# A change to a kernel

A Trainium2 kernel in raw Bass. Each change is traced through the code before it is run; then its result is given, and at the end why.

## The inputs

From the reference program:

~~~python
kernel_name = 'mk_hybrid_d2_jaxref_r8_2f9783'
~~~

The reference program's inputs, by name, type and shape:

~~~text
L0_attn_a_x: float32 [4, 512, 128]
L0_attn_a_w_qkv: float32 [128, 384]
L0_attn_a_w_proj: float32 [128, 128]
L0_attn_a_q_gamma: float32 [8]
L0_attn_a_q_beta: float32 [8]
L0_attn_a_k_gamma: float32 [8]
L0_attn_a_k_beta: float32 [8]
L0_attn_b_W_dq: float32 [128, 32]
L0_attn_b_W_uq: float32 [32, 128]
L0_attn_b_W_dkv: float32 [128, 32]
L0_attn_b_W_uk: float32 [32, 128]
L0_attn_b_W_uv: float32 [32, 128]
L0_attn_b_W_o: float32 [128, 128]
L0_ffn_Wqkv: float32 [6, 128, 3072]
L0_ffn_q_scale: float32 [6, 64]
L0_ffn_k_scale: float32 [6, 64]
L0_ffn_Wo: float32 [6, 1024, 128]
L0_ffn_ln_g: float32 [6, 128]
L0_ffn_ln_b: float32 [6, 128]
L0_ffn_W1: float32 [6, 128, 682]
L0_ffn_b1: float32 [6, 682]
L0_ffn_W2: float32 [6, 341, 128]
L0_ffn_b2: float32 [6, 128]
L1_attn_a_w_qkv: float32 [128, 384]
L1_attn_a_proj_matrix: float32 [16, 8, 32]
L1_attn_a_w_out: float32 [128, 128]
L1_attn_a_b_out: float32 [128]
L1_attn_b_w_qkv: float32 [3, 16, 8, 128]
L1_attn_b_w_o: float32 [128, 128]
L1_ffn_w_gate: int32 [384, 128]
L1_ffn_w_up: int32 [384, 128]
L1_ffn_w_down: int32 [128, 384]
~~~

## The kernel

This version passes the check below. Parts that the changes do not touch are left out, as marked.

~~~python
import numpy as np
from contextlib import ExitStack
import concourse.bass as bass
from concourse import mybir
from concourse.alu_op_type import AluOpType as ALU
F32 = mybir.dt.float32
BF16 = mybir.dt.bfloat16
I32 = mybir.dt.int32
ACT = mybir.ActivationFunctionType
AX = mybir.AxisListType
P = 128
BATCH, SEQ = 4, 512
TOK = BATCH * SEQ
EPS = 1e-5
DEPTH, HEADS, HD, WIN = 6, 16, 64, 32
INNER = HEADS * HD
QKV = 3 * INNER
FF = int(P * 4 * 2 / 3)
FF_ROWS = [min(P, FF - P * j) for j in range(3)]
TB = SEQ // P
KEYS = 2 * WIN
NEG = -1e30
SH, SD = 16, 8
SG = SH // 4
NORM_SCALE = 2.0 ** 16
AHEAD = 80
class Events:
    def __init__(self, sem, counted, name):
        self.sem, self.counted, self.name = sem, counted, name
        self.start = counted.get(name, 0)
    def at(self, n):
        return n + self.start
    def past(self, n):
        self.start += n
        self.counted[self.name] = self.counted.get(self.name, 0) + n
    def leave(self, n):
        self.counted[self.name] = self.counted.get(self.name, 0) + n
class Counts:
    def __init__(self, eng, turn, per_turn):
        self.eng, self.turn, self.per_turn, self.bases, self.ahead = eng, turn, per_turn, {}, 0
    def next(self):
        after = Counts(self.eng, self.turn, self.per_turn)
        after.bases, after.ahead = self.bases, self.ahead + 1
        return after
    def wait(self, e, n):
        k = self.per_turn[e]
        if k not in self.bases:
            base = self.turn * k
            self.bases[k] = base if isinstance(base, int) else self.eng.snap(base)
        self.eng.wait_ge(e.sem, self.bases[k] + (e.start + n + self.ahead * k))
# ... lines 51 to 83 left out
class Core:
    def __init__(self, nc, ctx, d):
# ... lines 86 to 94 left out
        self.ps = ctx.enter_context(nc.psum_tensor("ps", [P, 8, 512], F32))
        self.sems, self.counted = {}, {}
        self.arena = -(-nc.sbuf_base // 32) * 32
    def sb(self, ctx, name, shape, dt=F32):
        self.names += 1
        return ctx.enter_context(self.nc.sbuf_tensor(f"{name}_{self.names}", shape, dt))
    def events(self, *names):
        for n in names:
            if n not in self.sems:
                self.sems[n] = self.ctx.enter_context(self.nc.semaphore(n))
        got = [Events(self.sems[n], self.counted, n) for n in names]
        return got[0] if len(got) == 1 else got
    def region(self, start, size):
        at = [start]
        def place(name, shape, dt=F32):
            bytes_ = int(np.prod(shape[1:])) * (2 if dt == BF16 else 4)
            self.names += 1
            tile = self.nc.alloc_sbuf_tensor_at(f"{name}_{self.names}", shape, dt, offset=self.arena + at[0])
            at[0] += -(-bytes_ // 32) * 32
            assert at[0] <= start + size, (name, at[0] - start - size)
            return tile
        return place
EARLY, LATE = (0, 68160), (68160, 126976)
class Stage:
    def __init__(self, sync, gpsimd, tensor, scalar, vector):
        self.programs = {"sync": sync, "gpsimd": gpsimd, "tensor": tensor, "scalar": scalar, "vector": vector}
def weave(eng, name, stages, joins):
    now, taken = stages[0].programs[name](eng), 0
    for after, (start, pace) in zip(stages[1:], joins):
# ... lines 124 to 133 left out
def run(core, stages, joins=()):
    with core.nc.Block() as block:
        block.sync(lambda eng: weave(eng, "sync", stages, joins))
        block.gpsimd(lambda eng: weave(eng, "gpsimd", stages, joins))
        block.tensor(lambda eng: weave(eng, "tensor", stages, joins))
        block.scalar(lambda eng: weave(eng, "scalar", stages, joins))
        block.vector(lambda eng: weave(eng, "vector", stages, joins))
EPS_COL, LN_UP_COL = 0, 1
# ... lines 142 to 148 left out
        def _(sp):
            sp.dma_start(core.ident[:, :], d["identity"]).then_inc(loaded_id.sem, 16)
            sp.dma_start(xt[:, :, :], d["L0_attn_a_x"].rearrange("b (t p) c -> p (b t) c", p=P)).then_inc(loaded.sem, 16)
        @block.gpsimd
        def _(pool):
            pool.memset(core.mean_w[:, :], 1.0 / P).then_inc(made.sem, 1)
            pool.memset(core.small[:, EPS_COL:EPS_COL + 1], EPS).then_inc(made.sem, 1)
            pool.memset(core.small[:, LN_UP_COL:LN_UP_COL + 1], float(8.0 * np.log(2.0))).then_inc(made.sem, 1)
        @block.tensor
        def _(pe):
            pe.wait_ge(loaded_id.sem, 16)
            pe.wait_ge(loaded.sem, 16)
            for k in range(TOK // P):
                bank = k // 4 % 4
                last = pe.transpose(core.ps[:, bank, k % 4 * P:k % 4 * P + P], xt[:, k, :], core.ident[:, :])
                if k % 4 == 3:
                    last.then_inc(turned.sem, 1)
        @block.vector
        def _(dve):
            dve.wait_ge(loaded_id.sem, 16)
            dve.tensor_copy(core.ident16[:, :], core.ident[:, :])
            for b in range(BATCH):
                dve.wait_ge(turned.sem, b + 1)
                dve.tensor_copy(core.x[:, b * SEQ:(b + 1) * SEQ], core.ps[:, b, :]).then_inc(moved.sem, 1)
# ... lines 173 to 179 left out
        def _(pe):
            for k in range(TOK // P):
                last = pe.transpose(core.ps[:, k // 4, k % 4 * P:k % 4 * P + P], core.x[:, k * P:k * P + P], core.ident[:, :])
                if k % 4 == 3:
                    last.then_inc(turned.sem, 1)
        @block.vector
        def _(dve):
            for b in range(BATCH):
                dve.wait_ge(turned.sem, b + 1)
                dve.tensor_copy(yt[:, b * TB:b * TB + TB, :], core.ps[:, b, :].rearrange("p (t c) -> p t c", t=TB)).then_inc(moved.sem, 1)
        @block.sync
        def _(sp):
            for b in range(BATCH):
                sp.wait_ge(moved.sem, b + 1)
                sp.dma_start(d["out"][b].rearrange("(t p) c -> p t c", p=P), yt[:, b * TB:b * TB + TB, :]).then_inc(stored.sem, 16)
            sp.wait_ge(stored.sem, 16 * BATCH)
def normalise(core, add_z):
    nc, x, z, ps = core.nc, core.x, core.z, core.ps
# ... lines 198 to 206 left out
        def _(pe):
            for b in range(BATCH):
                if add_z:
                    pe.wait_ge(added.sem, added.at(b + 1))
                pe.matmul(ps[:, b, :], core.mean_w[:, :], x[:, cols[b]], start=True, stop=True).then_inc(mean.sem, 1)
            for b in range(BATCH):
                pe.wait_ge(squared.sem, squared.at(b + 1))
                pe.matmul(ps[:, 4 + b, :], core.mean_w[:, :], q[:, cols[b]], start=True, stop=True).then_inc(var.sem, 1)
        @block.vector
        def _(dve):
            if add_z:
                for b in range(BATCH):
                    dve.tensor_tensor(x[:, cols[b]], x[:, cols[b]], z[:, cols[b]], ALU.add).then_inc(added.sem, 1)
            for b in range(BATCH):
                if add_z:
                    dve.wait_ge(added.sem, added.at(b + 1))
                dve.wait_ge(mean.sem, mean.at(b + 1))
                dve.tensor_tensor(c[:, cols[b]], x[:, cols[b]], ps[:, b, :], ALU.subtract).then_inc(centred.sem, 1)
            for b in range(BATCH):
                dve.wait_ge(rstd.sem, rstd.at(b + 1))
                dve.tensor_tensor(z[:, cols[b]], c[:, cols[b]], r[:, cols[b]], ALU.mult).then_inc(done.sem, 1)
        @block.scalar
        def _(act):
            act.preload_act_table_set("natural_log_exp_and_others")
            for b in range(BATCH):
                act.wait_ge(centred.sem, centred.at(b + 1))
                act.activation(q[:, cols[b]], c[:, cols[b]], ACT.Square).then_inc(squared.sem, 1)
            for b in range(BATCH):
                act.wait_ge(var.sem, var.at(b + 1))
                act.activation(r[:, cols[b]], ps[:, 4 + b, :], ACT.Ln, bias=core.small[:, EPS_COL:EPS_COL + 1]).then_inc(ln.sem, 1)
            for b in range(BATCH):
                act.wait_ge(ln.sem, ln.at(b + 1))
                act.activation(r[:, cols[b]], r[:, cols[b]], ACT.Exp, scale=-0.5).then_inc(rstd.sem, 1)
# ... lines 240 to 243 left out
def add_z_to_x(core):
    nc, x, z = core.nc, core.x, core.z
    with nc.Block() as block:
        @block.vector
        def _(dve):
            dve.tensor_tensor(x[:, :], x[:, :], z[:, :], ALU.add)
STEPS_A_TURN = 2 * TB
TURNS = DEPTH * BATCH
STEPS = TURNS * STEPS_A_TURN
WINDOWS = SEQ // WIN
FF_AT = [P * j for j in range(3)]
PRE = 18
LN_AT = {0: -17, 1: -14, 2: -11, 3: 4}
def local_block(core, attention):
    nc, d, x, z, ps = core.nc, core.d, core.x, core.z, core.ps
# ... lines 259 to 274 left out
    LAG_TR, LAG_S, LAG_PN, LAG_AV = 1, 2, 3, 4
    N_STEPS = STEPS + 12
    PJ, TQ, TK, SB, VP, PO, FB = ps[:, 0:2, :], ps[:, 2, :], ps[:, 3, :], ps[:, 4, :], ps[:, 5, :], ps[:, 6, :], ps[:, 7, :]
    FF_LOADS_A_LAYER = 3
    def item(k, lag):
        m = k - lag
        return m if 0 <= m < STEPS else None
    def row_of(turn):
        return slice(turn % BATCH * SEQ, turn % BATCH * SEQ + SEQ)
    def ff_turn(k, at):
        turn, s = divmod(k - at, STEPS_A_TURN)
        return turn - 1 if s == 0 and 0 <= turn - 1 < TURNS else None
    early, late = core.region(*EARLY), core.region(*LATE)
    wq0, wvo0 = early("wq", [P, 2 * INNER]), early("wvo", [P, 4, 4 * P])
    scales = early("scales", [P, DEPTH, 2, 2, 2, HD // 2])
    base = early("base", [P, 2, TB, 2 * HD])
    rope0 = early("rope", [P, 2, TB, 2 * HD])
# ... lines 292 to 304 left out
    w2 = late("w2", [P, 2, 3, P])
    ffc = late("ffc", [P, 9, DEPTH])
    ffb = late("ffb", [P, 2, 2, 3])
    ssq = late("ssq", [P, 2, 16])
# ... lines 309 to 324 left out
    def ln_batch(k, lag):
        return next((b for b, at in LN_AT.items() if at == k - lag), None)
    def ln_bank(b):
        return ps[:, attention.row_bank if b < 3 else 7, :]
    def ln_tiles(b):
        return (sq[:, 0, :], sq[:, 1, :], sq[:, 1, :]) if b < 3 else (fc[:, :], fq[:, :], fq[:, :])
    def cols_of(b):
        return slice(b * SEQ, b * SEQ + SEQ)
    def sync(sp):
        def load_ff(l):
            w2d = d["L0_ffn_W2"][l]
            sp.dma_start(w1[:, l % 2, :], d["L0_ffn_W1"][l]).then_inc(ld_ff[l % 2].sem, 16)
            sp.dma_start(w2[:, l % 2, 0:2, :], w2d[0:2 * P, :].rearrange("(k p) c -> p k c", p=P)).then_inc(ld_ff[l % 2].sem, 16)
            sp.dma_start(w2[0:FF_ROWS[2], l % 2, 2, :], w2d[2 * P:FF, :]).then_inc(ld_ff[l % 2].sem, 16)
        def load_wq(l):
            sp.dma_start(wq[l % 2][:, :], d["L0_ffn_Wqkv"][l, :, 0:2 * INNER]).then_inc(ld_wq[l % 2].sem, 16)
        def load_wvo(l):
            sp.dma_start(wvo[l % 2][:, :, :], core.wvo[l].rearrange("p (j c) -> p j c", j=4)).then_inc(ld_wvo[l % 2].sem, 16)
        for k in range(-PRE, N_STEPS):
            if k == -PRE:
# ... lines 345 to 348 left out
                for s, name in enumerate(("L0_ffn_q_scale", "L0_ffn_k_scale")):
                    by_half = d[name].rearrange("l (e c) -> l e c", e=2)
                    for e in range(2):
                        half = by_half[:, e, :][None, :, :].to_broadcast([P, DEPTH, HD // 2])
                        sp.dma_start(scales[:, :, 0, s, e, :], half).then_inc(ld_tables.sem, 16)
                        sp.dma_start(scales[:, :, 1, s, 1 - e, :], half).then_inc(ld_tables.sem, 16)
# ... lines 355 to 366 left out
            l += 1
            if s == 0 and 1 <= l < DEPTH:
                if l >= 2:
                    sp.wait_ge(pj_ready.sem, pj_ready.at((l - 1) * BATCH * STEPS_A_TURN))
# ... lines 371 to 373 left out
                load_wvo(l)
            if s == 12 and 1 <= l < DEPTH:
                if l >= 2:
                    sp.wait_ge(w2_ready.sem, w2_ready.at((l - 1) * BATCH))
# ... lines 378 to 380 left out
        def shifted_row(turn):
            par = turn % 2
            col = turn % BATCH * SEQ
            pool.tensor_copy(xs[0:64, par, :], z[0:64, col:col + SEQ])
            pool.tensor_copy(xs[64:P, par, 1:SEQ], z[64:P, col:col + SEQ - 1]).then_inc(xs_done.sem, 1)
# ... lines 386 to 438 left out
        def values(n):
            turn, v = divmod(n, WINDOWS)
            l = turn // BATCH
            if n % (BATCH * WINDOWS) == 0:
                pe.wait_ge(ld_wvo[l % 2].sem, ld_wvo[l % 2].at(16 * (l // 2 + 1)))
            if n:
                pe.wait_ge(v_kept.sem, v_kept.at(n))
            for j in range(4):
                last = pe.matmul(VP[32 * j:32 * j + 32, :], xs[:, turn % 2, v * WIN:v * WIN + WIN], wvo[l % 2][:, j, :], start=True, stop=True)
            last.then_inc(vp_ready.sem, 1)
        def gate(a, j):
            l = a // BATCH
            at = FF + FF_AT[j]
            pe.matmul(FB[0:FF_ROWS[j], :], w1[:, l % 2, at:at + FF_ROWS[j]], fh[:, :], start=True, stop=True).then_inc(gate_ready.sem, 1)
        def value(a, j):
            l = a // BATCH
            at = FF_AT[j]
            pe.matmul(FB[0:FF_ROWS[j], :], w1[:, l % 2, at:at + FF_ROWS[j]], fh[:, :], start=True, stop=True).then_inc(value_ready.sem, 1)
# ... lines 457 to 589 left out
        def keep_values(n):
            turn, v = divmod(n, WINDOWS)
            act.wait_ge(vp_ready.sem, vp_ready.at(n + 1))
            if turn:
                last_use = min(2 * ((v + 1) // TB) + 1, STEPS_A_TURN - 1)
                act.wait_ge(av_ready.sem, av_ready.at((turn - 1) * STEPS_A_TURN + last_use + 1))
            act.activation(vs[:, v, :, :].rearrange("p u c -> p (u c)"), VP, ACT.Copy).then_inc(v_kept.sem, 1)
        def keep_gate(a, j):
            rows = FF_ROWS[j]
            l = a // BATCH
            act.wait_ge(bias_done.sem, bias_done.at(2 * l + 2))
            act.wait_ge(gate_ready.sem, gate_ready.at(3 * a + j + 1))
            act.activation(graw[0:rows, j, :], FB[0:rows, :], ACT.Identity, bias=ffb[0:rows, l % 2, 1, j:j + 1]).then_inc(gate_kept.sem, 1)
# ... lines 603 to 676 left out
        def tables(l):
            for kind in range(2):
                dve.tensor_tensor(rope[l % 2][:, kind, :, :], base[:, kind, :, :],
                                  scales[:, l, kind, :, :, :].rearrange("p s e c -> p (s e c)")[:, None, :].to_broadcast([P, TB, 2 * HD]), ALU.mult).then_inc(tables_done.sem, 1)
        def product(a, j):
            rows, l = FF_ROWS[j], a // BATCH
            dve.wait_ge(value_ready.sem, value_ready.at(3 * a + j + 1))
            dve.wait_ge(gelu_done.sem, gelu_done.at(a + 1))
            dve.scalar_tensor_tensor(fm[0:rows, j, :], FB[0:rows, :], ffb[0:rows, l % 2, 0, j:j + 1], gl[0:rows, j, :], ALU.add, ALU.mult).then_inc(fm_done.sem, 1)
# ... lines 686 to 789 left out
    for e in (zt_ready, mean_ready, var_ready, w2_ready, z_kept, fsq_done, fln_done, frs_done, gelu_done,
              z_attn, fc_done, fh_done, z_ffn, xs_done, fs_done):
        e.leave(TURNS)
    bias_mm.leave(DEPTH)
    bias_done.leave(2 * DEPTH)
    for e in (l_mean, l_centred, l_squared, l_var, l_ln, l_rstd, l_z):
        e.leave(BATCH)
    for e in (gate_ready, value_ready, gate_kept, fm_done):
        e.leave(3 * TURNS)
    tables_done.leave(1 + 2 * DEPTH)
    cleared.leave(3)
    ld_tables.leave(16 * 11)
    ld_ffc.leave(16 * 9)
    for par in range(2):
        ld_wq[par].leave(16 * DEPTH // 2)
        ld_wvo[par].leave(16 * DEPTH // 2)
        ld_ff[par].leave(16 * FF_LOADS_A_LAYER * DEPTH // 2)
    def early_free(eng):
        eng.wait_ge(vp_ready.sem, vp_ready.at(TURNS * WINDOWS))
        eng.wait_ge(rope_done.sem, rope_done.at(STEPS))
        eng.wait_ge(ss_done.sem, ss_done.at(STEPS))
        eng.wait_ge(band_set.sem, band_set.at(STEPS - 1))
    def turns_free(eng):
        eng.wait_ge(tk_ready.sem, tk_ready.at(STEPS))
    def attention_free(eng):
        eng.wait_ge(av_ready.sem, av_ready.at(STEPS))
    def z_final(eng, b):
        eng.wait_ge(z_ffn.sem, z_ffn.at(TURNS - BATCH + b + 1))
# ... lines 818 to 820 left out
def swiglu(core, first):
    nc, d, x, z, ps = core.nc, core.d, core.x, core.z, core.ps
    ld_w, floated, scaled, turned, kept = core.events("sw_ld", "sw_floated", "sw_scaled", "sw_turned", "sw_kept")
    gate_mm, up_mm, y_mm, silu_done, h_done, added = core.events("sw_gate", "sw_up", "sw_y", "sw_silu", "sw_h", "sw_added")
    T = 3
# ... lines 826 to 828 left out
        core.sw = core.region(sum(LATE) - size, size)("sw", [P, 3, T, P])
# ... lines 830 to 836 left out
            def _(sp):
                sp.dma_start(wi[:, 0, :, :], d["L1_ffn_w_gate"].rearrange("(t p) c -> p t c", p=P)).then_inc(ld_w.sem, 16)
                sp.dma_start(wi[:, 1, :, :], d["L1_ffn_w_up"].rearrange("(t p) c -> p t c", p=P)).then_inc(ld_w.sem, 16)
                sp.dma_start(wi[:, 2, :, :], d["L1_ffn_w_down"].rearrange("p (t c) -> p t c", c=P)).then_inc(ld_w.sem, 16)
            @block.vector
            def _(dve):
                dve.wait_ge(ld_w.sem, 48)
                dve.tensor_copy(wf[:, :, :, :], wi[:, :, :, :]).then_inc(floated.sem, 1)
                dve.wait_ge(floated.sem, 1)
                dve.tensor_scalar(wf[:, :, :, :], wf[:, :, :, :], float(np.float32(1.0 / 127.0)), None, ALU.mult).then_inc(scaled.sem, 1)
                for k in range(3):
                    dve.wait_ge(turned.sem, k + 1)
                    dve.tensor_copy(w[:, k, :, :], ps[:, k, 0:T * P].rearrange("p (t c) -> p t c", t=T)).then_inc(kept.sem, 1)
            @block.tensor
            def _(pe):
                pe.wait_ge(scaled.sem, 1)
                for k in range(3):
                    for t in range(T):
                        last = pe.transpose(ps[:, k, t * P:t * P + P], wf[:, k, t, :], core.ident[:, :])
                    last.then_inc(turned.sem, 1)
# ... lines 857 to 863 left out
        def _(pe):
            for e in (gate_mm, up_mm, y_mm):
                pe.sem_inc(e.sem, AHEAD)
            with pe.Fori(0, BATCH) as b:
                turn = Counts(pe, b, per_turn)
                zb = z[:, bass.ds(b * SEQ, SEQ)]
                for t in range(T):
                    turn.wait(silu_done, t + 1 - T)
                    pe.matmul(ps[:, t, :], w[:, 0, t, :], zb, start=True, stop=True).then_inc(gate_mm.sem, 1)
                    turn.wait(h_done, t + 1 - T)
                    pe.matmul(ps[:, T + t, :], w[:, 1, t, :], zb, start=True, stop=True).then_inc(up_mm.sem, 1)
                turn.wait(added, 0)
                for t in range(T):
                    turn.wait(h_done, t + 1)
                    last = pe.matmul(ps[:, 2 * T, :], w[:, 2, t, :], sh[:, t, :], start=t == 0, stop=t == T - 1)
                last.then_inc(y_mm.sem, 1)
        @block.scalar
        def _(act):
            act.sem_inc(silu_done.sem, AHEAD)
            act.preload_act_table(ACT.Silu)
            with act.Fori(0, BATCH) as b:
                turn = Counts(act, b, per_turn)
                for t in range(T):
                    turn.wait(gate_mm, t + 1)
                    turn.wait(h_done, t + 1 - T)
                    act.activation(sg[:, t, :], ps[:, t, :], ACT.Silu).then_inc(silu_done.sem, 1)
        @block.vector
        def _(dve):
            dve.sem_inc(h_done.sem, AHEAD)
            dve.sem_inc(added.sem, AHEAD)
            with dve.Fori(0, BATCH) as b:
                turn = Counts(dve, b, per_turn)
                for t in range(T):
                    turn.wait(y_mm, 0)
                    turn.wait(up_mm, t + 1)
                    turn.wait(silu_done, t + 1)
                    dve.tensor_tensor(sh[:, t, :], sg[:, t, :], ps[:, T + t, :], ALU.mult).then_inc(h_done.sem, 1)
                turn.wait(y_mm, 1)
                xb = x[:, bass.ds(b * SEQ, SEQ)]
                dve.tensor_tensor(xb, xb, ps[:, 2 * T, :], ALU.add).then_inc(added.sem, 1)
    for e, k in per_turn.items():
        e.past(BATCH * k)
PARTS = 3
STACK = PARTS * PARTS * SD
M_ROW = STACK
TWO_ONES = float(np.array([0x3F803F80], np.uint32).view(np.float32)[0])
def load_output_weights(core, sp, wp, w, sem):
    rows = w.rearrange("(g j c) m -> j c g m", g=SG, j=4)
    for j in range(4):
        sp.dma_start(wp[32 * j:32 * j + SD, :, :], rows[j]).then_inc(sem, 16)
ROW_ITEMS = BATCH * SH
ROW_GROUPS = BATCH * SG
def small_attention(core, kind, local=None):
    nc, d, x, z, ps = core.nc, core.d, core.x, core.z, core.ps
    causal = kind != "norm"
    add_z = kind == "latent"
    ev = core.events
    scale = float(SD) ** -0.5
    n = "L0_attn_a" if kind == "norm" else "L0_attn_b" if kind == "latent" else "L1_attn_b"
    if causal:
        q_pieces = [[(3, 0)], [(0, 0), (2, P)], [(1, 0)]]
        k_pieces = [[(0, 0)], [(1, 0), (3, 3 * P)], [(2, 0)]]
        part = {j: (off, SEQ - P * j) for j, off in enumerate((0, 512, 1024, 896))}
    else:
        q_pieces = [[(i, 0)] for i in range(TB)]
        k_pieces = [[(j, 0)] for j in range(TB)]
        part = {j: (512 * j, SEQ) for j in range(TB)}
    width = 1280 if causal else 2048
    NP = len(q_pieces)
    if kind == "latent":
        Q_BANKS, K_BANKS, AV_BANK, MISC_BANK, ROW_BANK = (1, 2, 3), (4, 5), 6, 7, 0
    else:
        Q_BANKS, K_BANKS, AV_BANK, MISC_BANK, ROW_BANK = (0, 1, 2), (3, 4), 5, 6, 7
    LAG = 7
    RING = 8
    TURN_VW, MAKE_VW = -25, -24
    AV_AT = {1: (0,), 2: (1,), 3: (2, 3)}
    FIRST, LAST = -SH - 11, ROW_ITEMS + LAG + 10
    ld_w, prep_dve, prep_pe, prep_pool, ones_set = ev("sa_ld_w", "sa_prep_dve", "sa_prep_pe", "sa_prep_pool", "sa_ones_set")
    mean_mm, var_mm, q_mm, k_mm, qvar_mm, kvar_mm, latent_mm, v_mm = ev(
        "n_mean", "n_var", "sa_q_mm", "sa_k_mm", "sa_qvar_mm", "sa_kvar_mm", "sa_latent_mm", "sa_v_mm")
    s_mm, mt_mm, st_mm, av_mm, sum_mm, y_mm = ev("sa_s_mm", "sa_mt_mm", "sa_st_mm", "sa_av_mm", "sa_sum_mm", "sa_y_mm")
    squared, row_ln, row_rstd, latent_kept, q_kept, k_kept, qk_squared, qk_ln, qk_rstd = ev(
        "n_squared", "n_ln", "n_rstd", "sa_latent_kept", "sa_q_kept", "sa_k_kept", "sa_qk_squared", "sa_qk_ln", "sa_qk_rstd")
    exp_done, out_kept, ln_done, recip_done = ev("sa_exp_done", "sa_out_kept", "sa_ln_done", "sa_recip_done")
    x_summed, centred, row_done, v_kept, max_done, mcut_done, out_normed, added = ev(
        "n_added", "n_centred", "n_done", "sa_v_kept", "sa_max_done", "sa_mcut_done", "sa_out_normed", "sa_added")
    qk_normed, qk_ready, cut_done = ev("sa_qk_normed", "sa_qk_ready", "sa_cut_done")
    cut_stored, ld_low, ld_high, *ld_m = ev("sa_cut_stored", "sa_ld_low", "sa_ld_high", "sa_ld_m_even", "sa_ld_m_odd")
    vw_turned, vw_made, vw_kept_act, vw_kept_dve, vw_out_act, vw_out_dve = ev(
        "vw_turned", "vw_made", "vw_kept_act", "vw_kept_dve", "vw_out_act", "vw_out_dve")
    ld_vw = ev(*(f"vw_ld_{l}" for l in range(DEPTH)))
    vw_stored = ev("vw_stored_even", "vw_stored_odd")
    loads = 2 * PARTS
    SLOT = PARTS * SD
    STACK_AT = (7, 9, 11)
    pieces = nc.dram_tensor(f"{kind}_pieces", (BATCH, PARTS, 2, P, SEQ), BF16, kind="Internal").ap()
    if kind == "norm":
        core.wvo = nc.dram_tensor("wvo_scratch", (DEPTH, P, 4 * 4 * P), F32, kind="Internal").ap()
    def layer_at(k, at):
        l, s = divmod(k - at, 2)
        return l if kind == "norm" and s == 0 and 0 <= l < DEPTH else None
    def batch_at(k, at):
        b, s = divmod(k - at, SH)
        return b + 1 if s == 0 and 0 <= b + 1 < BATCH else None
    def group_at(k, at):
        g, s = divmod(k - LAG - at, 4)
        return g if s == 0 and 0 <= g < ROW_GROUPS else None
    def head_at(k, lag):
        return k - lag if 0 <= k - lag < ROW_ITEMS else None
    def cols_of(b):
        return slice(b * SEQ, b * SEQ + SEQ)
    early, late = core.region(*EARLY), core.region(*LATE)
    w = early("w", [P, 3, P])
    mean8 = early("mean8", [P, P])
    x1 = early("x1", [P, 2, SEQ])
    xq = early("xq", [P, 2, SEQ])
    hb = early("hb", [P, 2, SEQ])
    xf = early("xf", [P, 2, SEQ])
    cut = early("cut", [P, PARTS, 2, SEQ], BF16)
    qs0, ks0 = early("qs", [P, SH, SEQ], BF16), early("ks", [P, SH, SEQ], BF16)
    lat = early("lat", [32, 2, 2, SEQ]) if kind == "latent" else None
    cmask = early("cmask", [P, P], BF16)
    nm = early("nm", [P, 2, 4, TB])
    mf = early("mf", [4 * TB, P])
    m1 = early("m1", [4 * TB, P])
    gb = early("gb", [P, 4])
    va = late("va", [P, 2, TB, SH, 32])
    qs1, ks1 = late("qs", [P, SH, SEQ], BF16), late("ks", [P, SH, SEQ], BF16)
    pt = late("pt", [P, RING, width])
    rr = late("rr", [P, 2, SEQ])
    on = late("on", [P, SG, SEQ])
    rest = early if kind == "norm" else late
    mcut = rest("mcut", [4 * TB, 2, PARTS, P], BF16)
    sums = rest("sums", [P, P])
    wp = rest("wp", [P, SG, P])
    ou = rest("ou", [P, 2, SEQ])
    qs, ks = (qs0, qs1), (ks0, ks1)
    if kind == "norm":
        wv = [pt[:, 2 + l, 0:INNER] for l in range(DEPTH)]
        wo = [pt[:, 2 + l, INNER:2 * INNER].rearrange("p (k c) -> p k c", c=P) for l in range(DEPTH)]
        wvo = [pt[:, i, :].rearrange("p (j c) -> p j c", j=4) for i in range(2)]
        wvt = [on[:, 2 * i:2 * i + 2, :].rearrange("p g (k c) -> p (g k) c", c=P) for i in range(2)]
    if kind == "latent":
        tmp = cut[:, 0:2, :, :].rearrange("p a b c -> p (a b c)").bitcast(F32).rearrange("p (s c) -> p s c", c=P)
    else:
        tmp = pt[:, 0, 0:4 * P].rearrange("p (s c) -> p s c", s=4)
    mean = pt[:, 1, 0:2 * SH].rearrange("p (s h) -> p s h", s=2)
    by_channel = lambda a: a.rearrange("p s (c h) -> p s h c", c=SD)
    by_head = lambda a: a.rearrange("p s (h c) -> p s h c", c=SD)
    n_ld = {"norm": 3 + 4 + 4, "latent": 7 + 4, "plain": 4}[kind]
    if kind != "latent":
        with nc.Block() as block:
            @block.gpsimd
            def _(pool):
                pool.memset(wp[:, :, :], 0.0).then_inc(prep_pool.sem, 1)
                pool.memset(tmp[:, 3, :], 0.0).then_inc(prep_pool.sem, 1)
                pool.memset(va[:, :, :, :, :], 0.0).then_inc(prep_pool.sem, 1)
                pool.wait_ge(prep_pool.sem, prep_pool.at(3))
                pool.memset(va[:, :, :, :, SD:SD + 1], 1.0).then_inc(prep_pool.sem, 1)
            @block.sync
            def _(sp):
                sp.dma_start(sums[:, :], d["sum_rows"]).then_inc(ld_w.sem, 16)
                if kind == "norm":
                    sp.dma_start(mean8[:, :], d["mean_of_8"]).then_inc(ld_w.sem, 16)
                    sp.dma_start(tmp[:, 0:3, :], d[f"{n}_w_qkv"].rearrange("p (s c) -> p s c", s=3)).then_inc(ld_w.sem, 16)
# ... lines 1030 to 1036 left out
                sp.wait_ge(prep_pool.sem, prep_pool.at(1))
                if kind == "norm":
                    load_output_weights(core, sp, wp, d[f"{n}_w_proj"], ld_w.sem)
                    for l in range(DEPTH):
                        sp.dma_start(wv[l], d["L0_ffn_Wqkv"][l, :, 2 * INNER:3 * INNER]).then_inc(ld_vw[l].sem, 16)
                        sp.dma_start(wo[l], d["L0_ffn_Wo"][l].rearrange("(k p) c -> p k c", p=P)).then_inc(ld_vw[l].sem, 16)
            @block.vector
            def _(dve):
                dve.wait_ge(ld_w.sem, ld_w.at(16 * n_ld))
                if kind == "norm":
                    heads = tmp[:, 0:2, :].rearrange("p s (h c) -> p s h c", c=SD)
                    dve.tensor_reduce(mean[:, :, :], heads, AX.X, ALU.add).then_inc(prep_dve.sem, 1)
# ... lines 1049 to 1069 left out
                def _(pe):
                    pe.wait_ge(ld_w.sem, ld_w.at(16 * n_ld))
                    for s in range(3):
                        last = pe.transpose(ps[:, 0, s * P:s * P + P], tmp[:, s, :], core.ident[:, :])
                    last.then_inc(prep_pe.sem, 1)
                    for g in range(SG):
                        pe.wait_ge(prep_dve.sem, prep_dve.at(2 + g))
                        pe.transpose(ps[:, 1, g * P:g * P + P], tmp[:, 3, :], core.ident[:, :]).then_inc(prep_pe.sem, 1)
    def sync(sp):
        def store_cut(b, p):
            sp.wait_ge(cut_done.sem, cut_done.at(5 * b + 2 * p + 1))
            sp.dma_start(pieces[b, p].rearrange("s r t -> r s t"), cut[:, p, :, :]).then_inc(cut_stored.sem, 16)
        def stack(b, s, p, heads, done):
            rows = (qs, ks)[s][b % 2][SLOT * p:SLOT * p + SLOT, heads, :]
            if s == 0:
                of_part = pieces[b, p, 0].rearrange("(c h) t -> c h t", c=SD)[:, heads, :].rearrange("c h t -> c (h t)")
                sp.dma_start(rows, of_part[:, None, :].to_broadcast([SD, PARTS, rows.shape[1] * SEQ])).then_inc(done.sem, 16)
            else:
                all_parts = pieces[b, :, 1].rearrange("e (c h) t -> c e h t", c=SD)[:, :, heads, :].rearrange("c e h t -> c e (h t)")
                sp.dma_start(rows, all_parts).then_inc(done.sem, 16)
        def maxima(g):
            b, gb_ = divmod(g, SG)
            sp.wait_ge(mcut_done.sem, mcut_done.at(6 * g + 6))
            for c in range(PARTS):
                sp.dma_start(qs[b % 2][M_ROW + c:M_ROW + c + 1, 4 * gb_:4 * gb_ + 4, :].rearrange("o h (i t) -> o (h i) t", i=TB), mcut[:, g % 2, c, :]).then_inc(ld_m[g % 2].sem, 16)
# ... lines 1095 to 1130 left out
    def gpsimd(pool):
        def set_ones(par):
            rows = ks[par][:, :, :].rearrange("r h t -> r (h t)").bitcast(F32)
            pool.memset(rows, TWO_ONES).then_inc(ones_set.sem, 1)
            pool.wait_ge(ones_set.sem, ones_set.at(par + 1))
        for k in range(FIRST, LAST):
# ... lines 1137 to 1148 left out
            if kind == "latent" and k == -1:
# ... lines 1150 to 1153 left out
                set_ones(1)
            if kind == "norm" and (b := batch_at(k, -1)) is not None:
                pool.wait_ge(qk_rstd.sem, qk_rstd.at(b + 1))
                pool.tensor_tensor(x1[:, :, :], xq[:, :, :], xf[:, :, :], ALU.mult).then_inc(qk_normed.sem, 1)
# ... lines 1158 to 1161 left out
            if (b := batch_at(k, 0)) is not None:
                if kind == "norm":
                    pool.wait_ge(qk_ready.sem, qk_ready.at(b + 1))
                else:
# ... lines 1166 to 1178 left out
            yield
    def tensor(pe):
        ROW = ps[:, ROW_BANK, :]
        def values(b):
            for t in range(TB):
                if kind == "latent":
                    last = pe.matmul(ROW[:, t * P:t * P + P], lat[:, b % 2, 1, t * P:t * P + P], mean8[0:32, :], start=True, stop=True)
                else:
                    last = pe.matmul(ROW[:, t * P:t * P + P], hb[:, b % 2, t * P:t * P + P], w[:, 2, :], start=True, stop=True)
            last.then_inc(v_mm.sem, 1)
        def prepare(k):
            if (b := batch_at(k, -10)) is not None:
                if add_z:
                    pe.wait_ge(x_summed.sem, x_summed.at(b + 1))
                if add_z and b == 0:
                    local.early_free(pe)
                if 1 <= b <= 2:
                    pe.wait_ge(v_kept.sem, v_kept.at(b))
                elif b and kind == "norm":
                    pe.wait_ge(qk_ln.sem, qk_ln.at(2 * b))
                elif b:
                    pe.wait_ge(k_kept.sem, k_kept.at(b))
                pe.matmul(ROW, core.mean_w[:, :], x[:, cols_of(b)], start=True, stop=True).then_inc(mean_mm.sem, 1)
            if (b := batch_at(k, -9)) is not None:
                pe.wait_ge(squared.sem, squared.at(b + 1))
                pe.matmul(ROW, core.mean_w[:, :], x1[:, 0, :], start=True, stop=True).then_inc(var_mm.sem, 1)
            if kind == "latent":
                if (b := batch_at(k, -7)) is not None:
                    pe.wait_ge(row_done.sem, row_done.at(b + 1))
                    if b == 0:
                        pe.wait_ge(prep_dve.sem, prep_dve.at(2))
                    pe.matmul(ROW[0:64, :], w[:, 0, 0:64], hb[:, b % 2, :], start=True, stop=True).then_inc(latent_mm.sem, 1)
                if (b := batch_at(k, -5)) is not None:
                    pe.wait_ge(latent_kept.sem, latent_kept.at(b + 1))
                    pe.matmul(ROW, w[0:32, 1, :], lat[:, b % 2, 0, :], start=True, stop=True).then_inc(q_mm.sem, 1)
            else:
                if (b := batch_at(k, -7)) is not None:
                    pe.wait_ge(row_done.sem, row_done.at(b + 1))
                    pe.matmul(ROW, w[:, 0, :], hb[:, b % 2, :], start=True, stop=True).then_inc(q_mm.sem, 1)
                if (b := batch_at(k, -6)) is not None:
                    pe.wait_ge(q_kept.sem, q_kept.at(b + 1))
                    pe.matmul(ROW, w[:, 1, :], hb[:, b % 2, :], start=True, stop=True).then_inc(k_mm.sem, 1)
            if (b := batch_at(k, 11)) is not None and b >= 2:
                if kind == "latent" and b + 1 < BATCH:
                    pe.wait_ge(q_kept.sem, q_kept.at(b + 2))
                elif b + 1 < BATCH:
                    pe.wait_ge(k_kept.sem, k_kept.at(b + 2))
                elif kind == "norm":
                    pe.wait_ge(qk_ln.sem, qk_ln.at(2 * b + 2))
                else:
                    pe.wait_ge(k_kept.sem, k_kept.at(b + 1))
                values(b)
            if kind == "latent" and (b := batch_at(k, -3)) is not None:
                pe.wait_ge(q_kept.sem, q_kept.at(b + 1))
                if b >= 3:
                    pe.wait_ge(v_kept.sem, v_kept.at(b))
                pe.matmul(ROW, w[0:32, 2, :], lat[:, b % 2, 1, :], start=True, stop=True).then_inc(k_mm.sem, 1)
            if kind == "norm":
                if (b := batch_at(k, -4)) is not None:
                    pe.wait_ge(qk_squared.sem, qk_squared.at(b + 1))
                    if b >= 3:
                        pe.wait_ge(v_kept.sem, v_kept.at(b))
                    pe.matmul(ROW, mean8[:, :], x1[:, 0, :], start=True, stop=True).then_inc(qvar_mm.sem, 1)
                if (b := batch_at(k, -3)) is not None:
                    pe.wait_ge(qk_ln.sem, qk_ln.at(2 * b + 1))
                    pe.matmul(ROW, mean8[:, :], x1[:, 1, :], start=True, stop=True).then_inc(kvar_mm.sem, 1)
            if (b := batch_at(k, 0)) is not None and b < 2:
                if kind == "norm":
                    pe.wait_ge(qk_ln.sem, qk_ln.at(2 * b + 2))
                else:
                    pe.wait_ge(k_kept.sem, k_kept.at(b + 1))
                values(b)
        def scores(k, n_):
            b, h = divmod(k, SH)
            i_ = NP * k + n_
            if n_ == 0 and h == 0:
                pe.wait_ge(ld_low.sem, ld_low.at(16 * loads * (b + 1)))
            if n_ == 0 and h == SH // 2 and b == 0:
                pe.wait_ge(ld_high.sem, ld_high.at(16 * loads))
            if i_ >= 3:
                pe.wait_ge(max_done.sem, max_done.at(i_ - 2))
            bank = ps[:, Q_BANKS[i_ % 3], :]
            for i, col in q_pieces[n_]:
                keys = P * (i + 1) if causal else SEQ
                if causal:
                    pe.matmul(bank[:, col + i * P:col + i * P + P], core.ident16[:, :], cmask[:, :], start=True, stop=False, skip_group_check=True)
                last = pe.matmul(bank[:, col:col + keys], qs[b % 2][0:STACK, h, i * P:i * P + P], ks[b % 2][0:STACK, h, 0:keys],
                                 start=not causal, stop=True, skip_group_check=True)
            last.then_inc(s_mm.sem, 1)
        def turned_scores(k, n_):
            b, h = divmod(k, SH)
            i_ = NP * k + n_
            if n_ == 0 and h % 4 == 0:
                g = k // 4
                pe.wait_ge(ld_m[g % 2].sem, ld_m[g % 2].at(16 * PARTS * (g // 2 + 1)))
            if i_ >= 2:
                pe.wait_ge(exp_done.sem, exp_done.at(i_ - 1))
            bank = ps[:, K_BANKS[i_ % 2], :]
            for j, col in k_pieces[n_]:
                q0 = P * j if causal else 0
                cols = part[j][1]
                if causal:
                    pe.matmul(bank[:, col:col + P], cmask[:, :], core.ident16[:, :], start=True, stop=False, skip_group_check=True)
                last = pe.matmul(bank[:, col:col + cols], ks[b % 2][0:M_ROW + PARTS, h, j * P:j * P + P],
                                 qs[b % 2][0:M_ROW + PARTS, h, q0:SEQ], start=not causal, stop=True, skip_group_check=True)
            last.then_inc(st_mm.sem, 1)
        for k in range(FIRST, LAST):
            hs, ht = head_at(k, 0), head_at(k, LAG)
            for n_ in range(NP):
                if hs is not None:
                    scores(hs, n_)
                if n_ == 1 and k % 4 == 0 and 0 <= k // 4 - 1 < ROW_GROUPS:
                    g = k // 4 - 1
                    pe.wait_ge(max_done.sem, max_done.at(4 * NP * (g + 1)))
                    if (before := group_at(k, 13)) is not None:
                        pe.wait_ge(ln_done.sem, ln_done.at(before + 1))
                        if before % SG == SG - 1:
                            pe.wait_ge(added.sem, added.at(before // SG + 1))
                    pe.matmul(ps[0:4 * TB, MISC_BANK, 0:P], nm[:, g % 2, :, :].rearrange("p h i -> p (h i)"), core.ident[:, :], start=True, stop=True).then_inc(mt_mm.sem, 1)
                if ht is not None:
                    turned_scores(ht, n_)
            for at, blocks in AV_AT.items():
                if (g := group_at(k, 4 + at)) is not None:
                    if at == 1:
                        pe.wait_ge(exp_done.sem, exp_done.at(4 * NP * (g + 1)))
                        pe.wait_ge(v_kept.sem, v_kept.at(g // SG + 1))
                        if g:
                            pe.wait_ge(out_kept.sem, out_kept.at(g))
                    for j in blocks:
                        off, cols = part[j]
                        for hh in range(4):
                            last = pe.matmul(ps[32 * hh:32 * hh + 32, AV_BANK, SEQ - cols:SEQ], va[:, g // SG % 2, j, 4 * (g % SG) + hh, :],
                                             pt[:, (4 * g + hh) % RING, off:off + cols], start=j == 0, stop=j == TB - 1, skip_group_check=True)
                    if at == 3:
                        last.then_inc(av_mm.sem, 1)
            if (g := group_at(k, 10)) is not None:
                pe.wait_ge(out_kept.sem, out_kept.at(g + 1))
                pe.wait_ge(mcut_done.sem, mcut_done.at(6 * min(g + 3, ROW_GROUPS - 1) + 1))
                pe.matmul(ps[:, MISC_BANK, :], sums[:, :], ou[:, g % 2, :], start=True, stop=True).then_inc(sum_mm.sem, 1)
            if (g := group_at(k, 12)) is not None and g % SG == SG - 1:
                pe.wait_ge(out_normed.sem, out_normed.at(g + 1))
                for gg in range(SG):
                    last = pe.matmul(ps[:, MISC_BANK, :], wp[:, gg, :], on[:, gg, :], start=gg == 0, stop=gg == SG - 1)
                last.then_inc(y_mm.sem, 1)
            prepare(k)
            if (l := layer_at(k, TURN_VW)) is not None:
                pe.wait_ge(ld_vw[l].sem, ld_vw[l].at(32))
                if l:
                    pe.wait_ge(vw_kept_act.sem, vw_kept_act.at(l))
                    pe.wait_ge(vw_kept_dve.sem, vw_kept_dve.at(l))
                for c in range(8):
                    last = pe.transpose(ps[:, c // 4, c % 4 * P:c % 4 * P + P], wv[l][:, c * P:c * P + P], core.ident[:, :])
                last.then_inc(vw_turned.sem, 1)
            if (l := layer_at(k, MAKE_VW)) is not None:
                pe.wait_ge(vw_kept_act.sem, vw_kept_act.at(l + 1))
                pe.wait_ge(vw_kept_dve.sem, vw_kept_dve.at(l + 1))
                if l:
                    pe.wait_ge(vw_out_act.sem, vw_out_act.at(l))
                    pe.wait_ge(vw_out_dve.sem, vw_out_dve.at(l))
                for c in range(8):
                    for e in range(2):
# ... lines 1340 to 1344 left out
    def scalar(act):
        ROW = ps[:, ROW_BANK, :]
        def prepare(k):
# ... lines 1348 to 1352 left out
            if (b := batch_at(k, -9)) is not None:
# ... lines 1354 to 1356 left out
                act.activation(xq[:, 1, :], xq[:, 1, :], ACT.Exp, scale=-0.5).then_inc(row_rstd.sem, 1)
            if kind == "norm":
                if (b := batch_at(k, -7)) is not None:
                    act.wait_ge(q_mm.sem, q_mm.at(b + 1))
# ... lines 1361 to 1375 left out
            if kind == "latent" and (b := batch_at(k, -7)) is not None:
# ... lines 1377 to 1381 left out
                last.then_inc(latent_kept.sem, 1)
            if kind != "norm":
                if (b := batch_at(k, -5 if kind == "latent" else -7)) is not None:
                    act.wait_ge(q_mm.sem, q_mm.at(b + 1))
# ... lines 1386 to 1389 left out
        for k in range(FIRST, LAST):
# ... lines 1391 to 1402 left out
            if (h := head_at(k, LAG)) is not None:
                if h == 0 and kind == "norm":
                    for i in range(2):
                        act.wait_ge(vw_stored[i].sem, vw_stored[i].at(16 * DEPTH // 2))
                if h >= RING:
                    act.wait_ge(av_mm.sem, av_mm.at((h - RING) // 4 + 1))
                for n_, piece in enumerate(k_pieces):
                    i_ = NP * h + n_
                    col = part[piece[0][0]][0]
                    cols = sum(part[j][1] for j, _ in piece)
                    act.wait_ge(st_mm.sem, st_mm.at(i_ + 1))
                    act.activation(pt[:, h % RING, col:col + cols], ps[:, K_BANKS[i_ % 2], 0:cols], ACT.Exp).then_inc(exp_done.sem, 1)
            if (g := group_at(k, 10)) is not None:
                act.wait_ge(sum_mm.sem, sum_mm.at(g + 1))
# ... lines 1417 to 1419 left out
            prepare(k)
            if (l := layer_at(k, TURN_VW)) is not None:
                act.wait_ge(vw_turned.sem, vw_turned.at(l + 1))
                act.activation(wvt[l % 2][:, 0:4, :], ps[:, 0, :].rearrange("p (k c) -> p k c", c=P), ACT.Copy).then_inc(vw_kept_act.sem, 1)
            if (l := layer_at(k, MAKE_VW)) is not None:
                act.wait_ge(vw_made.sem, vw_made.at(l + 1))
                if l >= 2:
                    act.wait_ge(vw_stored[l % 2].sem, vw_stored[l % 2].at(16 * (l // 2)))
                act.activation(wvo[l % 2][:, 0:2, :], ps[:, 2:4, :], ACT.Copy).then_inc(vw_out_act.sem, 1)
                act.wait_ge(vw_out_act.sem, vw_out_act.at(l + 1))
                act.wait_ge(vw_out_dve.sem, vw_out_dve.at(l + 1))
                act.dma_start(core.wvo[l], pt[:, l % 2, :]).then_inc(vw_stored[l % 2].sem, 16)
            yield
    def vector(dve):
        ROW = ps[:, ROW_BANK, :]
        def keep_values(b):
            dve.wait_ge(v_mm.sem, v_mm.at(b + 1))
            if b == 0:
                dve.wait_ge(prep_pool.sem, prep_pool.at(2 if kind == "latent" else 4))
            if b >= 2:
                dve.wait_ge(av_mm.sem, av_mm.at(SG * (b - 1)))
            dve.tensor_copy(va[:, b % 2, :, :, 0:SD], ROW.rearrange("p (t h c) -> p t h c", t=TB, h=SH)).then_inc(v_kept.sem, 1)
        for k in range(FIRST, LAST):
# ... lines 1443 to 1451 left out
            if (h := head_at(k, 0)) is not None:
# ... lines 1453 to 1455 left out
                for n_, piece in enumerate(q_pieces):
                    i_ = NP * h + n_
                    dve.wait_ge(s_mm.sem, s_mm.at(i_ + 1))
                    for i, col in piece:
                        keys = P * (i + 1) if causal else SEQ
                        last = dve.tensor_reduce(nm[:, g % 2, h % 4, i:i + 1], ps[:, Q_BANKS[i_ % 3], col:col + keys], AX.X, ALU.max, negate=True)
                    last.then_inc(max_done.sem, 1)
            if k % 4 == 0 and 0 <= k // 4 - 1 < ROW_GROUPS:
# ... lines 1464 to 1488 left out
            if (b := batch_at(k, -10)) is not None:
                dve.wait_ge(mean_mm.sem, mean_mm.at(b + 1))
                if b and kind == "norm":
                    dve.wait_ge(qk_normed.sem, qk_normed.at(b))
                dve.tensor_tensor(xq[:, 0, :], x[:, cols_of(b)], ROW, ALU.subtract).then_inc(centred.sem, 1)
# ... lines 1494 to 1500 left out
            if (b := batch_at(k, 0)) is not None and b < 2:
                keep_values(b)
            if (l := layer_at(k, TURN_VW)) is not None:
                dve.wait_ge(vw_turned.sem, vw_turned.at(l + 1))
                if l >= 2:
                    dve.wait_ge(vw_made.sem, vw_made.at(l - 1))
                dve.tensor_copy(wvt[l % 2][:, 4:8, :], ps[:, 1, :].rearrange("p (k c) -> p k c", c=P)).then_inc(vw_kept_dve.sem, 1)
            if (l := layer_at(k, MAKE_VW)) is not None:
                dve.wait_ge(vw_made.sem, vw_made.at(l + 1))
                if l >= 2:
                    dve.wait_ge(vw_stored[l % 2].sem, vw_stored[l % 2].at(16 * (l // 2)))
                dve.tensor_copy(wvo[l % 2][:, 2:4, :], ps[:, 4:6, :]).then_inc(vw_out_dve.sem, 1)
            yield
    for e in (mean_mm, var_mm, q_mm, k_mm, v_mm, y_mm, squared, row_ln, row_rstd, q_kept, k_kept, centred, row_done, v_kept, added):
        e.leave(BATCH)
    if kind == "norm":
        for e in (qvar_mm, kvar_mm, qk_squared, qk_rstd, qk_normed, qk_ready):
            e.leave(BATCH)
# ... lines 1519 to 1531 left out
    ld_w.leave(16 * n_ld)
    prep_dve.leave({"norm": 4, "latent": 2, "plain": 6}[kind])
    prep_pe.leave(5 if kind == "plain" else 0)
    prep_pool.leave(3 if kind == "latent" else 4)
# ... lines 1536 to 1540 left out
    def early_free(eng):
        eng.wait_ge(st_mm.sem, st_mm.at(NP * SH * (BATCH - 1)))
        eng.wait_ge(v_mm.sem, v_mm.at(BATCH))
        eng.wait_ge(cut_stored.sem, cut_stored.at(16 * PARTS * BATCH))
    def x_final(eng, b):
        eng.wait_ge(added.sem, added.at(b + 1))
    def row_free(eng):
        eng.wait_ge(v_kept.sem, v_kept.at(BATCH))
        if kind == "norm":
            eng.wait_ge(qk_ln.sem, qk_ln.at(2 * BATCH))
        else:
            eng.wait_ge(k_kept.sem, k_kept.at(BATCH))
    def all_free(eng):
        eng.wait_ge(added.sem, added.at(BATCH))
# ... lines 1555 to 1557 left out
def linear_attention(core):
    nc, d, x, z, ps = core.nc, core.d, core.x, core.z, core.ps
# ... lines 1560 to 1565 left out
    TILES = TB + SG
# ... lines 1567 to 1574 left out
    KV_BANK, SUM_BANK = 2, 3
# ... lines 1576 to 1597 left out
        def _(pool):
            pool.memset(wp[:, :, :], 0.0).then_inc(prep_pool.sem, 1)
            pool.memset(cols[:, 1:2], 1e-8).then_inc(prep_pool.sem, 1)
            pool.memset(va[:, :, :, :], 0.0).then_inc(prep_pool.sem, 1)
            pool.wait_ge(prep_pool.sem, prep_pool.at(3))
            pool.memset(va[:, :, :, SD:SD + 1], 1.0).then_inc(prep_pool.sem, 1)
        @block.sync
        def _(sp):
            sp.dma_start(w[:, :, :], d["L1_attn_a_w_qkv"].rearrange("p (s c) -> p s c", s=3)).then_inc(ld_w.sem, 16)
            sp.dma_start(pm[:, :], d["L1_attn_a_proj_matrix"].rearrange("h c f -> (h c) f")).then_inc(ld_w.sem, 16)
            sp.dma_start(hoc[:, :], d["head_of_channel"]).then_inc(ld_w.sem, 16)
            sp.dma_start(own[:, :], d["own_head"]).then_inc(ld_w.sem, 16)
            sp.dma_start(sums[:, :], d["sum_rows"]).then_inc(ld_w.sem, 16)
            sp.dma_start(cols[:, 0:1], d["L1_attn_a_b_out"].rearrange("(c a) -> c a", a=1)).then_inc(ld_w.sem, 16)
            sp.wait_ge(prep_pool.sem, prep_pool.at(1))
            load_output_weights(core, sp, wp, d["L1_attn_a_w_out"], ld_w.sem)
# ... lines 1614 to 1724 left out
_INS = ["L0_attn_a_x", "L0_attn_a_w_qkv", "L0_attn_a_w_proj", "L0_attn_a_q_gamma", "L0_attn_a_q_beta",
# ... lines 1726 to 1730 left out
INTO_LOCAL = (SH + 11 + ROW_ITEMS - 1, 1)
INTO_LATENT = (PRE + STEPS, 2)
def build(nc, d):
    with ExitStack() as ctx:
        core = Core(nc, ctx, d)
        load_and_transpose(core)
        norm = small_attention(core, "norm")
        first = local_block(core, norm)
        latent = small_attention(core, "latent", first)
        second = local_block(core, latent)
        run(core, [norm, first, latent, second], [INTO_LOCAL, INTO_LATENT, INTO_LOCAL])
        normalise(core, True)
        linear_attention(core)
# ... lines 1744 to 1749 left out
def kernel(**inputs):
# ... lines 1751 to 1758 left out
    for name, a in laid.items():
        arrays[f"in_{name}"] = a
        d[name] = nc.dram_tensor(f"in_{name}", a.shape, _mybir.dt.from_np(a.dtype), kind="ExternalInput").ap()
    d["out"] = nc.dram_tensor("out", (BATCH, SEQ, P), _mybir.dt.float32, kind="ExternalOutput").ap()
# ... lines 1763 to 1766 left out
~~~

## The check

Each version is built for the chip and then run in the instruction-level simulator with its race detector on. The run must end, and the outputs must be finite and agree with the reference within bounds. A version can fail by a data race, a semaphore race, a deadlock, NaN or inf, wrong values, a read of memory that it has not written, or a refusal by the build. The simulator fills memory that was never written with NaN and refuses most reads of bytes that still belong to an earlier tile.

## Change 1, to the kernel above

~~~diff
--- before.py
+++ after.py
@@ -936,7 +936,7 @@
         Q_BANKS, K_BANKS, AV_BANK, MISC_BANK, ROW_BANK = (0, 1, 2), (3, 4), 5, 6, 7
     LAG = 7
     RING = 8
-    TURN_VW, MAKE_VW = -25, -24
+    TURN_VW, MAKE_VW = -15, -14
     AV_AT = {1: (0,), 2: (1,), 3: (2, 3)}
     FIRST, LAST = -SH - 11, ROW_ITEMS + LAG + 10
     ld_w, prep_dve, prep_pe, prep_pool, ones_set = ev("sa_ld_w", "sa_prep_dve", "sa_prep_pe", "sa_prep_pool", "sa_ones_set")
@@ -1251,6 +1251,9 @@
         def scores(k, n_):
             b, h = divmod(k, SH)
             i_ = NP * k + n_
+            if kind == "norm" and i_ == 0:
+                pe.wait_ge(vw_out_act.sem, vw_out_act.at(DEPTH))
+                pe.wait_ge(vw_out_dve.sem, vw_out_dve.at(DEPTH))
             if n_ == 0 and h == 0:
                 pe.wait_ge(ld_low.sem, ld_low.at(16 * loads * (b + 1)))
             if n_ == 0 and h == SH // 2 and b == 0:
~~~

### Trace

1. Hunk 1 moves `TURN_VW, MAKE_VW` from -25, -24 to -15, -14. This shifts the steps at which `layer_at` runs the value/output weight products: PSUM banks 0-1 (turned weights), banks 2-5 (products), SBUF `wvt` inside `on`, `wvo`/`wv`/`wo` inside `pt`, and semaphores `vw_turned`, `vw_made`, `vw_kept_*`, `vw_out_*`, `vw_stored`. Hunk 2 adds two PE waits before the first score of "norm": `vw_out_act` and `vw_out_dve` at `DEPTH` = 6.

2. New schedule: `divmod(k - at, 2)` gives TURN at k = -15, -13, -11, -9, -7, -5 and MAKE at -14, -12, -10, -8, -6, -4. `FIRST` = -16-11 = -27, so all six layers lie inside the loop. The old schedule ended at -14, so both end before `head_at(k, 0)` becomes real at k = 0. No layer is dropped, and every count still reaches 6.

3. Do the products meet batch preparation in PSUM? `batch_at(k, -10)` gives batch 0 at k = -26 and batch 1 at k = -10. Norm preparation of batch 1 then falls at -10, -9, -7, -6, -4, -3. Its printed matmuls all write `ROW`, bank 7 for "norm". The products use banks 0-5, so the overlapping steps have disjoint banks.

4. Do the scores overwrite banks still being read? `scores(0, n_)` writes banks 0, 1, 2 at k = 0. Banks 0 and 1 were last read by the two `wvt` copies of layer 5, and PE's MAKE at k = -4 waits `vw_kept_act.at(6)` and `vw_kept_dve.at(6)` first. Bank 2 is read by ACT's `ps[:, 2:4, :]`, whose sixth increment is now waited on through `vw_out_act.at(DEPTH)`. Banks 4-5 are read by DVE's `ps[:, 4:6, :]`, covered by `vw_out_dve.at(DEPTH)`. The added waits precede every later PE write in banks 0-5, including `turned_scores` in banks 3 and 4 from k = 7 and the AV bank 5.

5. Are the new waits exact? Only ACT increments `vw_out_act` and only DVE increments `vw_out_dve`, once per layer. Layer 5's increment makes each 6, on completion of the copy. These names start at 0 for "norm", the first user. No other increment can satisfy either wait.

6. Could the new waits close a cycle? PE at k = 0 needs DVE and ACT to finish k = -4. ACT's MAKE(5) waits `vw_made.at(6)`, issued by PE at k = -4, then `vw_stored[1].at(32)`, the DMAs of layers 1 and 3, already issued by ACT. It then waits `vw_out_dve.at(6)`, whose DVE copy needs the same two things. None of these needs a score.

7. Does the new interleaving with batch 1 create a cycle? At k = -10, PE runs `prepare` (waiting `v_kept.at(1)`, produced by DVE at k = -16) and then MAKE(2). DVE does its centring before MAKE, with `qk_normed.at(1)` coming from Pool at k = -17. ACT runs `prepare(k)` before TURN and MAKE. At k = -9 and -7 the same order holds on each engine. Each visible wait points to an earlier step, or earlier in the same step. Parts of scalar, vector and gpsimd are left out and are not guessed at.

8. Is SBUF reused too early? `wv`/`wo` occupy `pt` slots 2-7 and the staging uses slots 0-1. The first Exp into `pt` is at k = `LAG` = 7. It follows `st_mm`, issued after PE's layer 5 matmuls, and for h = 0 ACT waits `vw_stored[i].at(48)` on both parities, three DMAs of 16 each. `wvt` lives in `on`; its normal use is for group outputs, for which `group_at` needs k at least 7 plus offset. PE has read `wvt` long before.

9. Double buffers: DVE at TURN(2), k = -11, waits `vw_made.at(1)` before overwriting `wvt[0]`. ACT's copy is covered because its own MAKE(0) waited `vw_made.at(1)`. The staging `wvo[l % 2]` waits for its stored count. These waits are relative to layers, so the shift leaves them valid.

10. Does the local block see `core.wvo` in time? `INTO_LOCAL` starts at 16+11+64-1 = 90 steps, k = 63, well after the DMAs are issued by k = -4. Exp at k = 7 waits for their full completion, and sync's `maxima` chain reaches later groups only after that.

11. No shapes, operands or sizes change, so the build meets nothing new. The riskiest access is the first score into bank 2 beside ACT's layer 5 copy, closed by `pe.wait_ge(vw_out_act.sem, vw_out_act.at(DEPTH))`. The forecast is that the version passes; a hidden line is the remaining risk.

Verdict before the run: it passes the check (chance of passing: 88 in 100).

### Result

The version passed the check. It also gave the right result on a Trainium2 chip.

## Why change 1 passed

A near version failed with a data race:

~~~text
PsumBankConflict: PSUM bank conflict (core 0): Activation READ(ps) and the earlier PE WRITE(ps) both use PSUM bank 2, partitions 0-31, and nothing orders them: the earlier instruction is PE instruction #179 and engine Activation is only synchronized with PE instructions through #175.
Prior Instruction I-5068 :  PE Matmult out=[dt.float32@ps_set+1024:[[4096, 128], [1, 512]]] in=[dt.bfloat16@ks_16_114_set:[[8192, 72], [1, 512]], dt.bfloat16@qs_15_113_set+256:[[8192, 72], [1, 128]]] start_tensor_calc=True stop_tensor_calc=True tile_size=(128, 128) tile_position=(0, 0)  update:S[sa_s_mm]++1
[cut]
~~~

From that version to this one:

~~~diff
--- before.py
+++ after.py
@@ -1252,4 +1252,7 @@
             b, h = divmod(k, SH)
             i_ = NP * k + n_
+            if kind == "norm" and i_ == 0:
+                pe.wait_ge(vw_out_act.sem, vw_out_act.at(DEPTH))
+                pe.wait_ge(vw_out_dve.sem, vw_out_dve.at(DEPTH))
             if n_ == 0 and h == 0:
                 pe.wait_ge(ld_low.sem, ld_low.at(16 * loads * (b + 1)))
~~~

The move puts the last product step, layer 5's MAKE, at k = -4, while `scores` begins at k = 0. Scores of "norm" use `Q_BANKS` (0, 1, 2), and ACT empties banks 2-3 with `act.activation(wvo[l % 2][:, 0:2, :], ps[:, 2:4, :], ACT.Copy)`. PE must therefore not write bank 2 until the sixth such copy is done. `pe.wait_ge(vw_out_act.sem, vw_out_act.at(DEPTH))`, placed before the first score, ensures it. The DVE wait does the same for `ps[:, 4:6, :]`.

The near version lacks only these waits. Its message names a PE write at `ps_set+1024` (bank 2) with `qs` at offset 256 and 72 rows, updating `sa_s_mm`: that is `scores(0, 2)`. The other side is an Activation read of bank 2, synchronized with PE only through #175, before #179. The reading line is not in the part of the message shown, but in the printed code of "norm" only the copy of `ps[:, 2:4, :]` reads bank 2 on ACT. The four PE matmuls that follow layer 5's products, one at k = -3 and then three scores, fit #176 to #179, so the read is layer 5's copy.

In the kernel before the change MAKE ended at k = -14. PE's batch 1 waits, such as `squared.at(b + 1)` at k = -9, then came between the copy and the scores, which likely ordered them; ACT's side is partly left out. After the move, the wait on `qk_ln.at(2 * b + 2)` stands in `prepare(0)`, behind the scores.

The rule comes from the PSUM page and the message: two engines on one bank and 32-partition quadrant need an order.

The trace in hindsight. The forecast was right. Step 4 decided it: it paired the scores' write of bank 2 with ACT's read of `ps[:, 2:4, :]` and named the wait that closes it. Steps 6 and 9 lean on `vw_made`, whose increment is in left-out lines, and step 7 on ACT and Pool code that is partly left out; step 10 relies on `weave` and on `load_wvo`'s call, also partly left out. The result settles these doubts for this version: no cycle and no race was found, and the chip run gave the right result. Whether the DVE wait alone is needed is not run.

To carry over. When setup work is moved nearer to the loop that reuses its PSUM banks, find the wait that orders the last evacuation of each bank before the first new matmul into it, and check that this wait stands ahead of that matmul in PE's own program.
